# A change to a kernel

A Trainium2 kernel in raw Bass. Each change is traced through the code before it is run; then its result is given, and at the end why.

## The inputs

The reference program's inputs, by name, type and shape:

~~~text
x: float32 [6250, 32]
src: int32 [100000]
dst: int32 [100000]
edge_attr3_2x32: float32 [100000, 2, 32]
edge_attr_2: float32 [100000, 2]
edge_attr_3: float32 [100000, 3]
L0_gnn_W1a: float32 [32, 64]
L0_gnn_b1a: float32 [64]
L0_gnn_W2a: float32 [64, 64]
L0_gnn_b2a: float32 [64]
L0_gnn_W1b: float32 [64, 64]
L0_gnn_b1b: float32 [64]
L0_gnn_W2b: float32 [64, 32]
L0_gnn_b2b: float32 [32]
L1_gnn_W1: float32 [32, 32]
L1_gnn_b1: float32 [32]
L1_gnn_W2s: float32 [32, 64]
L1_gnn_b2s: float32 [64]
L1_gnn_W2d: float32 [32, 64]
L1_gnn_b2d: float32 [64]
L1_gnn_attn: float32 [1, 2, 32]
L2_gnn_weight: float32 [4, 4, 32, 32]
L3_gnn_stn1_w: float32 [125, 1, 64]
L3_gnn_stn1_b: float32 [64]
L3_gnn_stn2_w: float32 [125, 64, 64]
L3_gnn_stn2_b: float32 [64]
L3_gnn_stn3_w: float32 [64, 64]
L3_gnn_stn3_b: float32 [64]
L3_gnn_stn4_w: float32 [64, 3]
L3_gnn_stn4_b: float32 [3]
L3_gnn_conv_w: float32 [125, 32, 32]
L3_gnn_conv_b: float32 [32]
~~~

## The kernel

This version passes the check below. Parts that the changes do not touch are left out, as marked.

~~~python
from contextlib import ExitStack, contextmanager
import concourse.bass as bass
import concourse.mybir as mybir
import numpy as np
F32 = mybir.dt.float32
BF16 = mybir.dt.bfloat16
I32 = mybir.dt.int32
ALU = mybir.AluOpType
ACT = mybir.ActivationFunctionType
AX = mybir.AxisListType
N, E = 6250, 100000
D_IN, D_HID, HEADS = 32, 64, 2
K3 = 125
P = 128
NE = 784
PARTS = ((0, 80, 782), (80, 48, 780))
# ... lines 17 to 19 left out
KEYS = NB + 1
# ... lines 21 to 36 left out
class Phase:
    def __init__(self, nc):
        self.nc, self.made = nc, []
# ... lines 40 to 43 left out
    def sems(self, *names):
        return [self.sem(n) for n in names]
@contextmanager
def phase(nc):
    ph = Phase(nc)
    with ExitStack() as ctx:
        ph.ctx = ctx
        yield ph
    nc.clear_and_free_semaphores(ph.made)
    nc.all_engine_barrier()
class Chain:
    def __init__(self, eng, sem):
        self.eng, self.sem, self.n = eng, sem, 0
    def after(self, ins):
        ins.then_inc(self.sem, 1)
        self.n += 1
        self.eng.wait_ge(self.sem, self.n)
# ... lines 61 to 64 left out
    def until(self, n):
        self.eng.wait_ge(self.sem, n)
    def again(self):
        self.eng.sem_clear(self.sem)
        self.n = 0
class Landings:
    HALF = T // 2
    def __init__(self, ph, name, buffers):
        self.of = [ph.sems(f"{name}{b}a", f"{name}{b}b") for b in range(buffers)]
        self.seen = ph.sem("paced")
# ... lines 75 to 81 left out
    def wait(self, eng, b, groups):
        eng.wait_ge(self.of[b][0], groups * (16 * self.HALF))
        eng.sem_inc(self.seen, 1)
        eng.wait_ge(self.of[b][1], groups * (16 * self.HALF))
class Spare:
    WIDTH = 192
    def __init__(self, k, ph):
        self.of = sb(k, ph, "spare", [LO, T, self.WIDTH])
        self.cleared, self.seen = ph.sems("cleared", "spared")
# ... lines 91 to 100 left out
def sb(k, ph, name, shape, dt=F32):
    ctx = ph.ctx if ph is not None else k.ctx
    return ctx.enter_context(k.nc.sbuf_tensor(f"{name}_{k.nc.next_id()}", shape, dt))
def pb(k, ph, name, shape, dt=F32):
# ... lines 105 to 119 left out
def edge_loads(eng, to, of, width, sem):
    for first, count, each, edge in edge_parts():
        flat = of[edge * width:(edge + count * each) * width].rearrange("(p f) -> p f", p=count)
        eng.dma_start(to[first:first + count, 0:each * width], flat).then_inc(sem, 16)
# ... lines 124 to 138 left out
    return eng.snap(k.registers[eng.engine][t], min_val=0, max_val=NB - 1)
# ... lines 140 to 147 left out
class PsumColumns:
    def __init__(self, k, ph, rows=None):
        self.k = k
        self.rows = sb(k, ph, "rows", [LO, T, LO], BF16) if rows is None else rows
        self.of = pb(k, ph, "column16", [LO, LO, T], BF16)
        self.rowed, self.columned = ph.sems("rowed", "columned")
# ... lines 154 to 166 left out
def constants_phase(k, weights, x):
# ... lines 168 to 178 left out
    with phase(nc) as ph:
# ... lines 180 to 183 left out
        made, own, cleared, loaded = ph.sems("made", "own", "cleared", "loaded")
        with nc.Block() as block:
            @block.gpsimd
            def _(pool):
                nc.gpsimd.iota(col_i[:], pattern=[[1, LO]], base=0, channel_multiplier=0).then_inc(made, 1)
                nc.gpsimd.iota(lane_i[:], pattern=[[1, 1]], base=0, channel_multiplier=1).then_inc(made, 1)
                nc.gpsimd.iota(diff_i[:], pattern=[[1, LO]], base=0, channel_multiplier=-1).then_inc(made, 1)
# ... lines 191 to 205 left out
            def _(dve):
# ... lines 207 to 210 left out
                dve.wait_ge(made, 3)
# ... lines 212 to 222 left out
class TableWeights:
    WIDE, SLIM, TENT = K3 * D_HID, K3 * D_IN, 16 * D_IN
    def __init__(self, k, stn2_w, conv_w, tent_w):
        self.of = stn2_w, conv_w, tent_w
# ... lines 227 to 233 left out
    def load(self, eng, sem):
        stn2_w, conv_w, tent_w = self.of
        for n in range(2):
            to = self.raw_wide[n * D_HID:(n + 1) * D_HID, :]
            eng.dma_start(to.rearrange("p (k o) -> p k o", k=K3), stn2_w.rearrange("k i o -> i k o")).then_inc(sem, 16)
# ... lines 239 to 247 left out
    def parts(self, k, ph):
        self.thirds = sb(k, ph, "thirds", [LO, self.step * SPLIT_STEPS], BF16)
    STEPS = 4
# ... lines 251 to 260 left out
    def store_wide(self, eng, sem):
        eng.dma_start(self.wide, self.raw_wide[:]).then_inc(sem, 16)
    def store_slim(self, eng, sem):
        eng.dma_start(self.slim, self.thirds[:, 0:self.SLIM + self.TENT]).then_inc(sem, 16)
    STORES = 16 * 2
class Sorter:
# ... lines 267 to 273 left out
    def one_hots(self, k, dve, g, b, column=None):
        column = k.column[:, 0:KEYS] if column is None else column
        at = self.key[:, bass.ds(g * T, T), :].rearrange("p t a -> p (t a)")
        return dve.tensor_tensor(self.one[b][:].rearrange("p t (a h) -> p (t a) h", a=2),
                                 mid(column, 2 * T), last(at, KEYS), ALU.is_equal)
FILL = 26
FILLS = SLOTS // (LO * FILL)
def fill_rows(eng, rows, tile, sem, n, count=1):
    parts = rows.rearrange("(n p t) f -> n p (t f)", p=LO, t=FILL)[bass.ds(n, count)].rearrange("n p f -> p n f")
    of = tile[:].rearrange("p t f -> p (t f)")
    eng.dma_start(parts, mid(of, count)).then_inc(sem, 16)
def load_phase(k, s, src, dst, uv, uvw, s_rows):
    nc = k.nc
    with phase(nc) as ph:
# ... lines 288 to 293 left out
        loaded, own, drawn, filled, hot, counted, cleared, weighed = ph.sems(
# ... lines 295 to 354 left out
def starts_phase(k, s, lists):
    nc = k.nc
    rows = G
    with phase(nc) as ph:
# ... lines 359 to 364 left out
        numbered, own, ready, stored, loaded, cleared = ph.sems(
            "numbered", "own", "ready", "stored", "loaded", "cleared")
        with nc.Block() as block:
# ... lines 368 to 371 left out
            def _(dve):
# ... lines 373 to 380 left out
                for n in range(2):
                    at = slice(n * KEYS, (n + 1) * KEYS)
# ... lines 383 to 397 left out
            def _(sp):
                sp.wait_ge(ready, 1)
                for n in range(2):
                    sp.dma_start(lists[n].rearrange("(p t) -> p t", t=T), found_i[:, n, :]).then_inc(stored, 16)
                sp.wait_ge(stored, 32)
# ... lines 403 to 406 left out
def place_phase(k, s, carried, s_rows, d_rows):
    nc = k.nc
    pairs = NE // T // 2
    with phase(nc) as ph:
# ... lines 411 to 419 left out
        hot, ranked, own, placed, headed, seen, fetched, drawn, filled, split, stored = ph.sems(
            "hot", "ranked", "own", "placed", "headed", "seen", "fetched", "drawn", "filled", "split", "stored")
        brought = ph.sems("brought0", "brought1")
        scattered = Landings(ph, "scattered", 2)
        def at(x, b):
            return x[b][0:P, :, 0:4 * 2 * KEYS].rearrange("p c (t h) -> p c t h", t=4)
        spare = Spare(k, ph)
        with nc.Block() as block:
            @block.vector
            def _(dve):
# ... lines 430 to 435 left out
                with dve.Fori(0, pairs) as i:
                    c.again()
                    for b in range(2):
# ... lines 439 to 446 left out
                        c.after(dve.tensor_tensor(at(rank_p, b), at(rank_p, b), s.one[b][:].rearrange("p (c t) h -> p c t h", c=2), ALU.mult))
                        c.after(dve.tensor_reduce(slot[:].rearrange("p (c t) a -> p c (t a)", c=2),
                                                  at(rank_p, b).rearrange("p c t (a h) -> p c (t a) h", a=2), AX.X, ALU.add))
# ... lines 450 to 459 left out
            def _(pe):
                with pe.Fori(0, pairs) as i:
                    for b in range(2):
# ... lines 463 to 465 left out
                        def upon(half, first, count):
                            at = rank_p[b][0:P, half, (first - 4 * half) * 2 * KEYS:(first - 4 * half + count) * 2 * KEYS]
                            return at.rearrange("p (t h) -> p t h", t=count)
# ... lines 469 to 479 left out
            def _(act):
                def heads(i, b):
                    scattered.wait(act, b, i)
                    at8 = bass.ds((i * 2 + b) * T, T)
                    nc.scalar.copy(row_now[b][:, :, 0:7], s.head[:, at8, :]).then_inc(headed, 1)
                    nc.scalar.copy(row_now[b][:].bitcast(I32)[:, :, SRC:DST + 1], s.key_i[:, at8, :]).then_inc(headed, 1)
# ... lines 486 to 495 left out
            def _(sp):
# ... lines 497 to 508 left out
                k.table_w.store_wide(sp, stored)
# ... lines 510 to 514 left out
                k.table_w.store_slim(sp, stored)
                sp.wait_ge(stored, TableWeights.STORES)
# ... lines 517 to 540 left out
class Spline:
    WIDTH = 4 * 3 + 2 * 3 + 2 * 2 + 2
    def __init__(self, k, ph, count=T, room=None):
# ... lines 544 to 552 left out
    def cell(self, dve, c, at):
        frac, rest = self.side[:, :, 1, :], self.side[:, :, 0, :]
        c.after(dve.tensor_scalar(frac, at, 4.0, None, ALU.mult))
# ... lines 556 to 562 left out
        for scale, of, more in ((10.0, node, whole[:, :, 0]), (5.0, flat, whole[:, :, 1]), (3.0, flat, self.upper[:])):
# ... lines 564 to 608 left out
def turn_phase(k, s_rows, d_rows, h16, sums):
    nc = k.nc
    with phase(nc) as ph:
# ... lines 612 to 624 left out
        hot, based, own, turned, copied, widened, picked, joined, summed, ready, seen = ph.sems(
# ... lines 626 to 631 left out
        with nc.Block() as block:
# ... lines 633 to 707 left out
            def _(act):
                with act.Fori(0, QUADS) as i:
                    for b in range(4):
                        g = i * 4 + b
                        act.wait_ge(turned, g + 1)
                        nc.scalar.copy(turned_s[:], turned_p[:]).then_inc(copied, 1)
                        nc.scalar.copy(hot_s[b % 2][:], hot16[b % 2][:].rearrange("p l t -> p t l")).then_inc(widened, 1)
                        act.wait_ge(loaded[b], i * 16 + 16)
                        act.sem_inc(seen, 1)
                        nc.scalar.copy(k.head_s[:, tiles(g), NODE], row[b][:].bitcast(I32)[:, :, DST])
                        nc.scalar.copy(k.head_s[:, tiles(g), UV:SRC], row[b][:, :, UV:SRC])
                        act.wait_ge(picked, g + 1)
                        nc.scalar.copy(row[b][:].bitcast(BF16)[:, :, 2 * S_W:], feat_p[:, :, 0:3 * D_IN]).then_inc(joined, 1)
# ... lines 721 to 739 left out
def first_sum_phase(k, d_rows, dest):
    nc = k.nc
    with phase(nc) as ph:
# ... lines 743 to 748 left out
        hot, kept, summed, ready, seen, own = ph.sems("hot", "kept", "summed", "ready", "seen", "own")
        loaded = [ph.sem(f"loaded{b}") for b in range(4)]
        with nc.Block() as block:
# ... lines 752 to 775 left out
            def _(act):
                act.sem_inc(kept, 8)
                with act.Fori(0, QUADS) as i:
                    for b in range(4):
# ... lines 780 to 782 left out
                        nc.scalar.copy(k.lo_d[:, to], row[b][:, :, DLO]).then_inc(kept, 1)
                        nc.scalar.copy(k.src_d[:, to], row[b][:].bitcast(I32)[:, :, SRC]).then_inc(kept, 1)
# ... lines 785 to 800 left out
class Layer:
    def __init__(self, weights, biases, C, end=None):
        self.weights, self.biases, self.C, self.end = weights, biases, C, end
    def hold(self, k, ph, K, blocks, onwards):
        self.K, self.blocks, self.onwards, self.ways = K, blocks, onwards, blocks // onwards
        self.weight = sb(k, ph, "weight", [blocks * K, self.ways, onwards * self.C])
        across_nodes = self.end is not None
        self.bias = sb(k, ph, "bias", [onwards * self.C, 1] if across_nodes else [LO, self.C]) if self.biases else None
        self.loads = blocks * len(self.weights) + len(self.biases) * (onwards if across_nodes else 1)
    def clear(self, dve):
        return dve.memset(self.weight[:], 0.0)
    def load(self, eng, sem):
        for n in range(self.blocks):
            col = n % self.onwards * self.C
            for of in self.weights:
                to = self.weight[n * self.K:(n + 1) * self.K, n // self.onwards, col:col + of.shape[1]]
                eng.dma_start(to, of).then_inc(sem, 16)
                col += of.shape[1]
        col = 0
        for of in self.biases:
            width = of.shape[0]
            if self.end is None:
                eng.dma_start(self.bias[:, col:col + width], across(of)).then_inc(sem, 16)
            else:
                for n in range(self.onwards):
                    to = self.bias[n * self.C + col:n * self.C + col + width]
                    eng.dma_start(to, of.rearrange("(c a) -> c a", a=1), allow_slow_non_contiguous=True).then_inc(sem, 16)
            col += width
def dense_phase(k, src, K, layers, finish, behind=None, shelf=None):
    nc = k.nc
    S = len(layers) - 1
# ... lines 832 to 843 left out
    with phase(nc) as ph:
# ... lines 845 to 852 left out
        turned, back, taken, own, cleared, weighed, ready = ph.sems("turned", "back", "taken", "own", "cleared", "weighed", "ready")
        shelved, stored, storing = ph.sems("shelved", "stored", "storing")
        copied = [ph.sem(f"copied{s}") for s in range(S + 1)]
        made = [ph.sem(f"made{s}") for s in range(S)]
# ... lines 857 to 862 left out
        with nc.Block() as block:
            @block.sync
            def _(sp):
# ... lines 866 to 868 left out
                if shelf is not None:
                    table, of = shelf
                    rows = table.rearrange("(j p) f -> p j f", p=LO)
                    for n, (first, count) in enumerate(chunks):
                        sp.wait_ge(shelved, n + 1)
                        sp.sem_inc(storing, 1)
                        sp.dma_start(rows[:, first:first + count, :], of[:, first:first + count, :]).then_inc(stored, 16)
                    sp.wait_ge(stored, 16 * len(chunks))
            @block.tensor
            def _(pe):
                for step in range(len(chunks) + lags[-1]):
                    for s in range(S + 1, -1, -1):
# ... lines 881 to 885 left out
                        if s == 0:
                            if n >= 2:
                                pe.wait_ge(copied[0], n - 1)
                            for q, blocks in stacks(0, count):
                                of = src[:, first + q:first + q + blocks, :]
                                of = of.rearrange("p j f -> p (j f)") if blocks > 1 else src[:, first + q, :]
                                at = q // packs[0] * LO
                                m = nc.tensor.transpose(in_p[b][0:blocks * K, at:at + LO], of, k.ident[:])
# ... lines 894 to 902 left out
                        if s <= S:
# ... lines 904 to 909 left out
                            m.then_inc(made[s - 1], 1)
                        else:
                            if n >= 2:
                                pe.wait_ge(taken, n - 1)
                            for q, blocks in stacks(S, count):
                                at = q // packs[S] * LO
                                m = nc.tensor.matmul(out_p[b][:, q:q + blocks, :].rearrange("p j f -> p (j f)"),
                                                     of[0:blocks * layer.K, at:at + LO], layer.weight[0:blocks * layer.K, 0, 0:blocks * C_out],
# ... lines 918 to 920 left out
            def _(act):
                for step in range(len(chunks) + lags[-2] + 1):
                    for s in range(S, -1, -1):
# ... lines 924 to 928 left out
                        if s == 0:
                            act.wait_ge(turned, n + 1)
                            if n >= 2:
                                act.wait_ge(made[0] if S else back, n - 1)
                            nc.scalar.copy(stage[0][b][0:rows, 0:cols], in_p[b][0:rows, 0:cols]).then_inc(copied[0], 1)
# ... lines 934 to 937 left out
                        else:
# ... lines 939 to 941 left out
                            act.wait_ge(made[s - 1], n + 1)
                            if n >= 2:
                                act.wait_ge(made[s] if s < S else back, n - 1)
# ... lines 945 to 947 left out
            def _(dve):
# ... lines 949 to 952 left out
                def raised(s, n):
# ... lines 954 to 959 left out
                    dve.wait_ge(made[s - 1], n + 1)
                    if n >= 2:
                        dve.wait_ge(made[s] if s < S else back, n - 1)
# ... lines 963 to 995 left out
def copy_to(dest):
    def finish(dve, c, made, bias, first, count):
        to = dest[:, first:first + count, :]
        return dve.tensor_copy(to, made) if bias is None else dve.tensor_tensor(to, made, bias, ALU.add)
# ... lines 1000 to 1011 left out
def over_zero_to(dest):
    def finish(dve, c, made, bias, first, count):
        to = dest[:, first:first + count, :]
        c.after(dve.tensor_tensor(to, made, bias, ALU.add))
        return dve.tensor_scalar(to, to, 0.0, None, ALU.max)
    return finish
def add_to(dest):
    def finish(dve, c, made, bias, first, count):
        to = dest[:, first:first + count, :]
        c.after(dve.tensor_tensor(to, to, bias, ALU.add))
        return dve.tensor_tensor(to, to, made, ALU.add)
# ... lines 1023 to 1031 left out
def add_phase(k, dest, other):
    def body(dve, c, ph):
        dve.tensor_tensor(dest[:], dest[:], other[:], ALU.add)
    dve_phase(k, body)
def norm_phase(k, x, dest):
    nc = k.nc
    with phase(nc) as ph:
        mean, var, root = (sb(k, ph, n, [LO, NB]) for n in ("mean", "var", "root"))
        cent, sq = sb(k, ph, "cent", [LO, NB, D_IN]), sb(k, ph, "sq", [LO, NB, D_IN])
        own, ready, rooted = ph.sems("own", "ready", "rooted")
# ... lines 1042 to 1059 left out
def elu_phase(k, v, C, bias=None, degree=None):
    nc = k.nc
    with phase(nc) as ph:
        low, d = sb(k, ph, "low", [LO, NB, C]), sb(k, ph, "d", [LO, NB])
        own, ready, exped = ph.sems("own", "ready", "exped")
# ... lines 1065 to 1084 left out
class Table:
    STEPS = 4
    def __init__(self, k, ph, src, K, weights, C, rows, side, wide, piece, table, tail=None, shared=False, banks=5, zs=2):
        self.k, self.src, self.K, self.C, self.rows, self.side = k, src, K, C, rows, side
# ... lines 1089 to 1094 left out
        self.parts = len(self.counts)
        self.pieces = -(-self.parts // piece)
# ... lines 1097 to 1099 left out
        self.takers = [s % 2 if shared else 0 for s in range(2 * self.parts)]
# ... lines 1101 to 1111 left out
        self.taken, self.seen, self.flipped, self.copied, self.made, self.weighed = ph.sems(
            "taken", "seen", "flipped", "copied", "made", "weighed")
        self.ready, self.waited, self.asked = ph.sems("ready", "waited", "asked")
        self.out = ph.sems("out_scalar", "out_vector")
        self.stored = [ph.sem(f"stored{z}") for z in range(zs)]
# ... lines 1117 to 1119 left out
        for to, of in zip(self.weights, self.weights_of):
            sp.dma_start(to[:], of).then_inc(self.weighed, 16)
        sp.wait_ge(self.weighed, 16 * len(self.weights))
    def parts_of(self, h):
        return range(h * self.piece, min(self.parts, (h + 1) * self.piece))
    def rows_of(self, h):
        return sum(self.counts[q] for q in self.parts_of(h))
    def store(self, sp, g, b, i):
        cells, unit = self.cells, self.unit
        to = self.flat[:, bass.ds(g, 1), :].rearrange("p a (c r u) -> p (a c) r u", c=cells, r=self.rows)
        for h in range(self.pieces):
            nth, upto = b * self.pieces + h, b * self.parts + self.parts_of(h)[-1] + 1
            for e in sorted(set(self.takers)):
                sp.wait_ge(self.out[e], (i + 1) * self.of_pair(e) + self.of_pair(e, upto))
                sp.sem_inc(self.asked, 1)
            first, rows = self.starts[self.parts_of(h)[0]], self.rows_of(h)
            of = self.z[nth % self.zs][:, 0:rows * cells * unit].rearrange("p (c r u) -> p c r u", c=cells, r=rows)
            sp.dma_start(to[:, :, first:first + rows, :].rearrange("p c r u -> p c (r u)"),
                         of.rearrange("p c r u -> p c (r u)")).then_inc(self.stored[nth % self.zs], 16)
# ... lines 1139 to 1145 left out
        to, rest = self.now[b], self.rest[b][:]
# ... lines 1147 to 1154 left out
    def begin_copies(self, act):
        act.sem_inc(self.out[0], self.of_pair(0))
        act.wait_ge(self.flipped, 1)
        self.k.nc.scalar.copy(self.turned[0][:], self.turned_p[:, 0:len(self.stacks), :]).then_inc(self.copied, 1)
    def take(self, eng, copy, taker, g, b, i):
        C, side, unit, cells, wide = self.C, self.side, self.unit, self.cells, self.wide * self.C
        for h in range(self.pieces):
            nth = b * self.pieces + h
            mine = [q for q in self.parts_of(h) if self.takers[b * self.parts + q] == taker]
            if not mine:
                continue
            z, first, rows = self.z[nth % self.zs], self.starts[self.parts_of(h)[0]], self.rows_of(h)
            eng.wait_ge(self.stored[nth % self.zs], (i * (2 * self.pieces // self.zs) + nth // self.zs) * 16)
            eng.sem_inc(self.seen if taker == 0 else self.waited, 1)
            if self.tail is not None:
                to = window(z[:], wide, [(unit, cells * rows), (1, unit - wide)])
                copy(to, self.tail[:, bass.ds(g, 1), :].broadcast_to([LO, cells * rows, unit - wide]))
            for q in mine:
                r, n = self.starts[q] - first, self.counts[q]
                eng.wait_ge(self.made, g * self.parts + (q + 1))
                to = window(z[:], r * unit, [(rows * unit, cells), (unit, n), (1, wide)])
                of = window(self.made_p[(b * self.parts + q) % self.banks][:], 0, [(self.step * C, cells), (side * C, n), (1, wide)])
                copy(to, of).then_inc(self.out[taker], 1)
    def scalar(self, act, g, b, i, more=True):
        nc = self.k.nc
        if more:
            act.wait_ge(self.flipped, g + 2)
            nc.scalar.copy(self.turned[1 - b][:], self.turned_p[:, 0:len(self.stacks), :]).then_inc(self.copied, 1)
        self.take(act, nc.scalar.copy, 0, g, b, i)
# ... lines 1184 to 1192 left out
    def multiply(self, pe, g, b, i, parts):
        nc, banks, one, pair = self.k.nc, self.banks, self.side * self.C, 2 * self.parts
        if parts[0] == 0:
            pe.wait_ge(self.copied, g + 1)
            pe.sem_inc(self.ready, 1)
        for q in parts:
            s = b * self.parts + q
            had = s - banks if s >= banks else max(n for n in range(pair) if n % banks == s % banks)
            e = self.takers[had]
            pe.wait_ge(self.out[e], (i + 1 if s >= banks else i) * self.of_pair(e) + self.of_pair(e, had + 1))
            w, at = self.counts[q] * one, self.starts[q] * one
            for n, (stack, weight, rows) in enumerate(self.terms):
                m = nc.tensor.matmul(self.made_p[s % banks][:, 0:w], self.turned[b][0:rows, stack, :],
                                     weight[0:rows, at:at + w], start=n == 0, stop=n == len(self.terms) - 1)
            m.then_inc(self.made, 1)
    def finish(self, eng):
        whole = NB // 2 * (2 * self.pieces // self.zs)
        for z in range(self.zs):
            eng.wait_ge(self.stored[z], 16 * (whole + sum(n % self.zs == z for n in range(self.pieces))))
def table_phase(k, *args, **kw):
    with phase(k.nc) as ph:
# ... lines 1214 to 1217 left out
        with k.nc.Block() as block_:
# ... lines 1219 to 1223 left out
            def _(dve):
# ... lines 1225 to 1229 left out
                with dve.Fori(0, NB // 2 - 1) as i:
                    c.again()
                    for b in range(2):
                        dve.wait_ge(table.flipped, i * 2 + (b + 1))
                        table.three(dve, c, block(i * 2 + (b + 2)), b)
                        if shared:
                            table.take(dve, dve.tensor_copy, 1, i * 2 + b, b, i)
                dve.wait_ge(table.flipped, NB - 2)
                table.three(dve, c, table.src[:, NB - 1, :], 0)
                if shared:
                    for g in range(NB - 3, NB):
                        table.take(dve, dve.tensor_copy, 1, g, g % 2, g // 2)
# ... lines 1242 to 1248 left out
            @block_.tensor
            def _(pe):
                table.flip(pe, 0, 0)
                pe.wait_ge(table.weighed, 16 * len(table.weights))
                with pe.Fori(0, NB // 2) as i:
                    for b in range(2):
                        g = i * 2 + b
                        table.flip(pe, g + 1, 1 - b)
                        table.multiply(pe, g, b, i, range(table.parts))
                table.multiply(pe, NB - 1, 0, NB // 2, range(table.parts))
class PairTable:
# ... lines 1260 to 1266 stand in the diff
        self.unit, self.col = wide * C, 5 * C
        self.flat = table.rearrange("(j p c) f -> p j (c f)", j=NB, p=LO)
        self.weights_of = weights
        self.weights = sb(k, ph, "weights", [LO, self.PARTS * self.col])
        self.now = sb(k, ph, "now", [LO, 2, self.K])
        self.turned = sb(k, ph, "turned", [LO, LO])
        self.z = [sb(k, ph, "z", [LO, self.PIECE * self.cells * self.unit]) for _ in range(self.ZS)]
        self.turned_p = pb(k, ph, "turned_p", [LO, LO])
# ... lines 1275 to 1281 stand in the diff
    def pieces(self, blocks):
        return [(h, j) for h in range(self.PARTS // self.PIECE) for j in range(blocks)]
    def uses(self, z):
        return sum((2 * h + j) % self.ZS == z for h, j in self.pieces(2))
    def at(self, q, j, blocks):
        return q * blocks + j
    def store(self, sp, i, blocks=2):
# ... lines 1289 to 1295 stand in the diff
                         self.z[z][:].rearrange("p (c x) -> p c x", c=cells)).then_inc(self.stored[z], 16)
    def sync(self, sp):
        sp.dma_start(self.weights[:], self.weights_of).then_inc(self.weighed, 16)
        sp.wait_ge(self.weighed, 16)
        with sp.Fori(0, self.PAIRS) as i:
            self.store(sp, i)
        self.store(sp, self.PAIRS, 1)
        for z in range(self.ZS):
            last_one = sum((2 * h) % self.ZS == z for h in range(self.PARTS // self.PIECE))
            sp.wait_ge(self.stored[z], 16 * (self.PAIRS * self.uses(z) + last_one))
    def pair(self, dve, i):
# ... lines 1307 to 1311 left out
    def single_ahead(self, dve):
        dve.wait_ge(self.flipped, self.PAIRS)
        dve.sem_inc(self.seen, 1)
        dve.tensor_copy(self.now[:, 0, :], self.src[:, NB - 1, :]).then_inc(self.taken, 1)
    def flip(self, pe, i):
        pe.wait_ge(self.taken, i + 1)
        pe.sem_inc(self.ready, 1)
        pe.wait_ge(self.copied, i)
        of = self.now[:].rearrange("p a k -> p (a k)")
        self.k.nc.tensor.transpose(self.turned_p[:], of, self.k.ident[:]).then_inc(self.flipped, 1)
    def multiply(self, pe, i, parts, blocks=2):
        nc, K = self.k.nc, self.K
        if parts[0] == 0:
            pe.wait_ge(self.copied, i + 1)
            pe.sem_inc(self.ready, 1)
# ... lines 1327 to 1334 stand in the diff
    def turned_copy(self, act, i, blocks=2):
        act.wait_ge(self.flipped, i + 1)
        act.wait_ge(self.made, i * self.STEPS)
# ... lines 1338 to 1366 stand in the diff
        self.K, self.C = K, C
        self.table = dram(k, "corners", [NN * self.CELLS * 25 * self.WIDE, C])
    def making_pairs(self, h, weights):
        return h, weights, self.C, self.WIDE, self.table
    def making(self, h, weights):
        return h, self.K, weights, self.C, 25, 5, self.WIDE, 5 if self.C == D_HID else 3, self.table
AHEAD = 3
class Indices:
    def __init__(self, k, ph, of, buffers=4):
        self.of, self.ahead = of, buffers - 1
        self.now = [sb(k, ph, "now", [LO, T], I32) for _ in range(buffers)]
        self.ready, self.seen = ph.sem("indexed"), ph.sem("seen")
# ... lines 1379 to 1385 left out
        to, H = self.now[b][:, n * T // 2:(n + 1) * T // 2], T // 2
# ... lines 1387 to 1391 left out
def gather(pool, to, table, indices, i, b, gathered, half=None, spare=None):
# ... lines 1393 to 1402 left out
def second_sum_phase(k, table, dest, making):
    nc = k.nc
    with phase(nc) as ph:
# ... lines 1406 to 1409 left out
        hot, summed, own, seen, filed = ph.sems("hot", "summed", "own", "seen", "filed")
        gathered = Landings(ph, "gathered", 4)
        indices = Indices(k, ph, k.src_d)
        other = PairTable(k, ph, *making)
        spare = Spare(k, ph)
        with nc.Block() as block:
            @block.gpsimd
            def _(pool):
                spare.begin(pool)
                with pool.Fori(0, QUADS) as i:
                    for b in range(4):
                        pool.wait_ge(indices.ready, i * 4 + (b + 1))
                        pool.sem_inc(seen, 1)
                        gather(pool, got, table, indices, i, b, gathered, spare=spare)
            @block.vector
            def _(dve):
                c = Chain(dve, own)
# ... lines 1427 to 1433 stand in the diff
                    load_blocks(k, dve, k.of_dst, g - 1)
                    now = blocks_of(k, dve)
                    dve.wait_ge(summed, g + 1)
                    for t in range(T):
                        to = at_block(dest, now[t])
                        c.after(dve.tensor_tensor(to, to, sum_p[1 - b2][:, t, :], ALU.add))
                    indices.put(dve, g + 3, (b + 3) % 4)
                with dve.Fori(0, other.PAIRS - 1) as i:
                    c.again()
                    for b in range(4):
# ... lines 1444 to 1454 stand in the diff
                    to = at_block(dest, block_of(k, dve, t))
                    c.after(dve.tensor_tensor(to, to, sum_p[(G - 1) % 2][:, t, :], ALU.add))
            def sums(pe, i, b):
                g, b2 = i * 4 + b, b % 2
                pe.wait_ge(hot, g + 1)
                gathered.wait(pe, b, i + 1)
                for t in range(T):
                    for n in range(3):
                        m = nc.tensor.matmul(sum_p[b2][:, t, :], hot_d[b2][:, :, t], got[b][:, t, n * D_HID:(n + 1) * D_HID],
                                             start=n == 0, stop=n == 2)
                m.then_inc(summed, 1)
            @block.sync
            def _(sp):
                other.sync(sp)
            @block.tensor
            def _(pe):
                nc.tensor.matmul(sum_p[1][:].rearrange("p t f -> p (t f)"), k.zero16[:], zeros(k),
                                 start=True, stop=True).then_inc(summed, 1)
                other.flip(pe, 0)
                pe.wait_ge(other.weighed, 16)
                quarters = (0, 7, 13, 19, other.PARTS)
                with pe.Fori(0, other.PAIRS) as i:
                    for b in range(4):
                        other.multiply(pe, i, range(quarters[b], quarters[b + 1]))
                        if b == 3:
                            other.flip(pe, i + 1)
                        sums(pe, i, b)
                other.multiply(pe, other.PAIRS, range(other.PARTS), 1)
                for i in range(other.PAIRS, QUADS):
# ... lines 1484 to 1486 left out
            def _(act):
                act.dma_start(k.lod_by_lane.rearrange("(g p t) -> p g t", p=LO, t=T),
                              k.lo_d[:, 0:G * T].rearrange("p (g t) -> p g t", t=T)).then_inc(filed, 16)
                other.scalar(act)
                act.wait_ge(filed, 16)
def tent_phase(k, table, t16, dest):
    nc = k.nc
    W = 2 * D_IN + 4
    RING, NINE = 8, 9
    with phase(nc) as ph:
# ... lines 1497 to 1508 left out
        hot, based, crossed, widened, picked, taken, summed, own, stepped, seen = ph.sems(
# ... lines 1510 to 1518 left out
        rows = k.lo_rows.rearrange("(g x) -> g x", g=G)
# ... lines 1520 to 1524 left out
        with nc.Block() as block:
# ... lines 1526 to 1591 left out
            def _(act):
                def cross(g, quad, b8):
# ... lines 1594 to 1599 left out
                    steps.after(m)
                    nc.scalar.activation(to, to, ACT.Relu, bias=1.0, scale=-1.0).then_inc(crossed, 1)
                def group_of(g, b8):
                    act.wait_ge(hot, g + 1)
                    nc.scalar.copy(hot_s[b8 % 4][:], hot16[b8 % 4][:].rearrange("p l t -> p t l")).then_inc(widened, 1)
                steps = Chain(act, stepped)
# ... lines 1606 to 1608 left out
                with act.Fori(0, LAPS) as i:
                    steps.again()
# ... lines 1611 to 1616 left out
            def _(pe):
                def pick(quad, n):
                    pe.wait_ge(crossed, quad * 4 + 8)
                    pe.wait_ge(taken, quad + 1)
                    for b in range(4):
                        load_blocks(k, pe, k.of_src, quad * 4 + b)
                        now = blocks_of(k, pe)
                        for t in range(T):
                            at = (b * T + t) * NINE
                            m = nc.tensor.matmul(here_p[n][:, at:at + NINE], crossed_s[n * 4 + b][:, :, t],
# ... lines 1627 to 1652 left out
class Corners:
# ... lines 1654 to 1659 left out
    def some(self, g, part, at, dims):
        span = Convolution.SPAN
        return window(g[:], (part * self.PART * span + at) * self.C, dims)
    def part(self, dve, c, at, weights, msg, part):
        C, tile = self.C, (Convolution.SPAN * self.C, self.PART)
        now = slice(part * self.PART, (part + 1) * self.PART)
        for n in range(4):
            v = self.some(at, part, n // 2 * 15 + n % 2 * 3, [tile, (C, 2), (1, C)])
            m = dve.tensor_tensor(v, v, last(weights[:, now, 2 * n:2 * n + 2], C), ALU.mult)
        c.after(m)
        for a in range(2):
            to = self.some(at, part, a * 15, [tile, (3 * C, 2), (1, C)])
            m = dve.tensor_tensor(to, to, self.some(at, part, a * 15 + 1, [tile, (3 * C, 2), (1, C)]), ALU.add)
        c.after(m)
        return dve.tensor_tensor(msg[:, :, now], self.some(at, part, 0, [(15 * C, 2), tile, (1, C)]),
                                 self.some(at, part, 3, [(15 * C, 2), tile, (1, C)]), ALU.add)
    def weigh(self, dve, c, at, weights, prod):
        for n in range(4):
            m = dve.tensor_tensor(prod[:, :, 2 * n:2 * n + 2, :], self.corner(at, n // 2, n % 2, 0, 2),
# ... lines 1679 to 1682 left out
def spline_phase(k, conv, dest):
    nc = k.nc
    C = conv.C
    with phase(nc) as ph:
# ... lines 1687 to 1696 left out
        hot, based, weighed, widened, summed, own, seen = ph.sems("hot", "based", "weighed", "widened", "summed", "own", "seen")
# ... lines 1698 to 1701 left out
        with nc.Block() as block:
# ... lines 1703 to 1735 left out
            def _(act):
                with act.Fori(0, QUADS) as i:
                    for b in range(4):
                        g = i * 4 + b
                        act.wait_ge(based, g + 1)
                        nc.scalar.copy(weight[b % 2], k.spline_w[:, tiles(g), :]).then_inc(weighed, 1)
                        act.wait_ge(hot, g + 1)
                        nc.scalar.copy(hot_s[b][:], hot16[b][:].rearrange("p l t -> p t l")).then_inc(widened, 1)
# ... lines 1744 to 1759 left out
class Splits:
    STEPS = 4
    def __init__(self, k, ph, shape):
        self.rest, self.seen = sb(k, ph, "rest", shape), ph.sem("seen")
# ... lines 1764 to 1771 left out
def lanes_phase(k):
    nc = k.nc
    full, rest = G * T // LO, G * T % LO
    with phase(nc) as ph:
        lanes = sb(k, ph, "lanes", [LO, full + 1, LO], BF16)
        turned_p = pb(k, ph, "turned_p", [LO, full + 1, LO], BF16)
        turned, copied, filed = ph.sems("turned", "copied", "filed")
        with nc.Block() as block:
# ... lines 1780 to 1785 left out
            def _(act):
                act.wait_ge(turned, 1)
                nc.scalar.copy(lanes[:, 0:full, :], turned_p[:, 0:full, :]).then_inc(copied, 1)
                nc.scalar.copy(lanes[0:rest, full, :], turned_p[0:rest, full, :]).then_inc(copied, 1)
# ... lines 1790 to 1793 left out
def score_phase(k, table, feat, d_rows, a):
# ... lines 1795 to 1798 left out
    with phase(nc) as ph:
# ... lines 1800 to 1819 left out
        loaded, stored = ([ph.sem(f"{n}{b}") for b in range(4)] for n in ("loaded", "stored"))
# ... lines 1821 to 1824 left out
        rows, rows_by_lane = (x.rearrange("(g x) -> g x", g=G) for x in (k.lod_rows, k.lod_by_lane))
# ... lines 1826 to 1835 left out
        def over_quads(eng, step, end, again=None):
# ... lines 1837 to 1839 left out
            with eng.Fori(0, LAPS) as i:
# ... lines 1841 to 1847 left out
        with nc.Block() as block:
            @block.sync
            def _(sp):
# ... lines 1851 to 1863 left out
                def step(q, h, b):
# ... lines 1865 to 1878 left out
                    if fixed(q, 0, QUADS - 1):
                        sp.wait_ge(stored[b], q * 32 + 32)
# ... lines 1881 to 1901 left out
            def _(dve):
# ... lines 1903 to 1929 left out
                def maxima(g, count, b2):
# ... lines 1931 to 1933 left out
                    at = over[b2][:].rearrange("p l t h -> p (l t) h")
                    half = LO // 2
                    c.after(dve.scalar_tensor_tensor(at, last(apart[b2][:].rearrange("p l t -> p (l t)"), HEADS), -BIG, at, ALU.mult, ALU.add))
# ... lines 1937 to 2008 left out
            def _(act):
                def turn(g, b):
                    act.wait_ge(earlied, g * 16 + 16)
                    act.sem_inc(seen, 1)
                    steps.after(nc.scalar.activation(early[:], early[:], ACT.Abs, bias=k.lane[:], scale=-1.0))
                    nc.scalar.activation(turned_s[b][:], early[:], ACT.Relu, bias=1.0, scale=-1.0).then_inc(turned, 1)
                def cross(g, q, h, b):
# ... lines 2016 to 2018 left out
                    if fixed(q, 2, QUADS):
                        act.wait_ge(stored[b], q * 32 - 32)
# ... lines 2021 to 2025 left out
                def step(q, h, b):
# ... lines 2027 to 2035 left out
                    if fixed(q, 0, QUADS):
                        act.wait_ge(multiplied, g + 1)
                        act.sem_inc(seen, 1)
                        act.dma_start(group(a.prods, g), prod[b][:]).then_inc(stored[b], 16)
                        act.wait_ge(crossed, g + 1)
                        act.dma_start(group(a.turned, g), turned16[h * 4 + b][:]).then_inc(stored[b], 16)
                steps = Chain(act, stepped)
                for g in range(4):
                    turn(g, g)
                over_quads(act, step, QUADS + 2, steps.again)
                for b in range(4):
                    act.wait_ge(stored[b], QUADS * 32)
def factors_phase(k, lists, a):
    nc = k.nc
    M = G * T
    with phase(nc) as ph:
# ... lines 2052 to 2055 left out
        loaded, own, ready, exped, filed = ph.sems("loaded", "own", "ready", "exped", "filed")
# ... lines 2057 to 2104 left out
def message_phase(k, a, dest, conv, shift):
    nc = k.nc
    H, C = T * HEADS, conv.C
    with phase(nc) as ph:
# ... lines 2109 to 2118 left out
        picked, weighed, exped, based_d, summed_d, hot_made, own, fetched, seen = ph.sems(
# ... lines 2120 to 2128 left out
        hot, based_s, summed_s, asked, stepped = ph.sems("hot", "based_s", "summed_s", "asked", "stepped")
        asked_p, fetched_a = ph.sems("asked_p", "fetched_a")
# ... lines 2131 to 2138 left out
        with nc.Block() as block:
# ... lines 2140 to 2151 left out
            def _(pool):
                with pool.Fori(0, G // 2) as i:
                    for b in range(2):
                        def half(n):
                            pool.wait_ge(indices.ready, i * 4 + (2 * b + n + 1))
                            pool.sem_inc(asked, 1)
# ... lines 2158 to 2193 left out
            def _(dve):
                c = Chain(dve, own)
                def sums_and_softmax(g, b):
# ... lines 2197 to 2205 left out
                    made = c.step(dve.tensor_reduce(total[:], per_head(ex), AX.X, ALU.add))
                    c.until(added)
                    added = add(1)
                    c.until(made)
                    made = c.step(dve.reciprocal(total[:], total[:]))
                    c.until(added)
                    added = add(2)
                    c.until(made)
                    made = c.step(dve.tensor_tensor(per_head(ex), per_head(ex), last(total[:], D_IN), ALU.mult))
                    c.until(added)
                    added = add(3)
                    c.until(made)
# ... lines 2218 to 2258 left out
            def _(act):
                steps = Chain(act, stepped)
                def one_hots(g, b2):
                    act.wait_ge(summed_s, g)
                    act.sem_inc(fetched_a, 1)
                    nc.scalar.copy(lo_now[:, 0], k.lo_d[:, tiles(g)])
                    steps.after(nc.scalar.copy(lo_now[:, 1], k.lo_s[:, tiles(g)]))
# ... lines 2266 to 2277 left out
                with act.Fori(0, QUADS) as i:
                    steps.again()
                    for b in range(4):
# ... lines 2281 to 2285 left out
                        at = per_head(prod[b])
# ... lines 2287 to 2380 left out
def program(nc, x, src, dst, edge_attr3_2x32, edge_attr_2, edge_attr_3, W1a, b1a, W2a, b2a, W1b, b1b, W2b, b2b,
# ... lines 2382 to 2386 left out
    with ExitStack() as ctx:
# ... lines 2388 to 2438 left out
        with phase(nc) as ph:
            stored = ph.sem("stored")
            with nc.Block() as block:
                @block.sync
                def _(sp):
                    full = (NB - 1) * LO
                    sp.dma_start(out[0:full].rearrange("(j p) f -> p j f", p=LO), k.xs[:, 0:NB - 1, :]).then_inc(stored, 16)
                    sp.dma_start(out[full:N], k.xs[0:LAST, NB - 1, :]).then_inc(stored, 16)
                    sp.wait_ge(stored, 32)
# ... lines 2448 to 2467 left out
~~~

## The check

Each version is built for the chip and then run in the instruction-level simulator with its race detector on. The run must end, and the outputs must be finite and agree with the reference within bounds. A version can fail by a data race, a semaphore race, a deadlock, NaN or inf, wrong values, a read of memory that it has not written, or a refusal by the build. The simulator fills memory that was never written with NaN and refuses most reads of bytes that still belong to an earlier tile.

## Change 1, to the kernel above

~~~diff
--- before.py
+++ after.py
@@ -1260,7 +1260,6 @@
     PAIRS, PARTS = NB // 2, 25
     STEPS = 2 * PARTS
     BANKS, ZS, PIECE = 4, 4, 5
-    BEFORE = (48, 49, 46, 47)
     def __init__(self, k, ph, src, weights, C, wide, table):
         self.k, self.src, self.K, self.C = k, src, D_HID, C
         self.wide, self.cells = wide, 4 // (wide - 1)
@@ -1275,7 +1274,8 @@
         self.made_p = [pb(k, ph, f"made_p{n}", [LO, 512]) for n in range(self.BANKS)]
         self.taken, self.seen, self.flipped, self.copied, self.made, self.weighed = ph.sems(
             "taken", "seen", "flipped", "copied", "made", "weighed")
-        self.ready, self.waited, self.asked, self.out = ph.sems("ready", "waited", "asked", "out")
+        self.ready, self.waited, self.asked, self.looked = ph.sems("ready", "waited", "asked", "looked")
+        self.out = ph.sems("out0", "out1")
         self.stored = [ph.sem(f"stored{z}") for z in range(self.ZS)]
     def steps(self, blocks):
         return [(q, j) for q in range(self.PARTS) for j in range(blocks)]
@@ -1289,7 +1289,7 @@
         cells, unit, rows = self.cells, self.unit, self.PIECE
         for h, j in self.pieces(blocks):
             z = (2 * h + j) % self.ZS
-            sp.wait_ge(self.out, i * self.STEPS + (self.STEPS + self.at(h * rows + rows - 1, j, blocks) + 1))
+            sp.wait_ge(self.out[j], i * self.PARTS + (self.PARTS + h * rows + rows))
             sp.sem_inc(self.asked, 1)
             to = self.flat[:, bass.ds(i * 2 + j, 1), :].rearrange("p a (c r u) -> p (a c) r u", c=cells, r=self.PARTS)
             sp.dma_start(to[:, :, h * rows:h * rows + rows, :].rearrange("p c r u -> p c (r u)"),
@@ -1327,8 +1327,7 @@
         for q in parts:
             for j in range(blocks):
                 s = 2 * q + j
-                had = self.STEPS + self.at(q - 2, j, blocks) if q >= 2 else self.BEFORE[s]
-                pe.wait_ge(self.out, i * self.STEPS + (had + 1))
+                pe.wait_ge(self.out[j], i * self.PARTS + (self.PARTS + max(q - 1, 0)))
                 rows = slice(j * K, (j + 1) * K)
                 nc.tensor.matmul(self.made_p[s % self.BANKS][:, 0:self.col], self.turned[rows, :],
                                  self.weights[rows, q * self.col:(q + 1) * self.col], start=True, stop=True).then_inc(self.made, 1)
@@ -1338,29 +1337,33 @@
         act.sem_inc(self.waited, 1)
         rows = blocks * self.K
         self.k.nc.scalar.copy(self.turned[0:rows, :], self.turned_p[0:rows, :]).then_inc(self.copied, 1)
-    def take(self, act, i, blocks=2):
+    def take(self, eng, copy, seen, i, j, parts, blocks=2):
         C, cells, unit, rows = self.C, self.cells, self.unit, self.PIECE
-        for q, j in self.steps(blocks):
+        for q in parts:
             h, r = q // rows, q % rows
             n = 2 * h + j
             z = self.z[n % self.ZS]
             if r == 0:
-                act.wait_ge(self.stored[n % self.ZS], i * (16 * self.uses(n % self.ZS)) + 16 * (n // self.ZS))
-                act.sem_inc(self.waited, 1)
-            act.wait_ge(self.made, i * self.STEPS + (self.at(q, j, blocks) + 1))
+                eng.wait_ge(self.stored[n % self.ZS], i * (16 * self.uses(n % self.ZS)) + 16 * (n // self.ZS))
+                eng.sem_inc(seen, 1)
+            eng.wait_ge(self.made, i * self.STEPS + (self.at(q, j, blocks) + 1))
             to = window(z[:], r * unit, [(rows * unit, cells), (1, unit)])
             of = window(self.made_p[(2 * q + j) % self.BANKS][:], 0, [((self.wide - 1) * C, cells), (1, unit)])
-            self.k.nc.scalar.copy(to, of).then_inc(self.out, 1)
+            copy(to, of).then_inc(self.out[j], 1)
+    def odd(self, dve, i, parts):
+        self.take(dve, dve.tensor_copy, self.looked, i, 1, parts)
+    def even(self, act, i, blocks=2):
+        self.take(act, self.k.nc.scalar.copy, self.waited, i, 0, range(self.PARTS), blocks)
     def scalar(self, act):
-        act.sem_inc(self.out, self.STEPS)
+        act.sem_inc(self.out[0], self.PARTS)
         act.wait_ge(self.flipped, 1)
         self.k.nc.scalar.copy(self.turned[:], self.turned_p[:]).then_inc(self.copied, 1)
         with act.Fori(0, self.PAIRS - 1) as i:
-            self.take(act, i)
+            self.even(act, i)
             self.turned_copy(act, i + 1)
-        self.take(act, self.PAIRS - 1)
+        self.even(act, self.PAIRS - 1)
         self.turned_copy(act, self.PAIRS, 1)
-        self.take(act, self.PAIRS, 1)
+        self.even(act, self.PAIRS, 1)
 class Convolution:
     WIDE, SPAN, CELLS = 3, 20, 2
     def __init__(self, k, K, C):
@@ -1427,7 +1430,9 @@
                 fill_columns(k, dve, c, column16)
                 indices.first(dve)
                 other.pair(dve, 0)
+                dve.sem_inc(other.out[1], other.PARTS)
                 c.after(dve.memset(dest[:], 0.0))
+                quarters = (0, 7, 13, 19, other.PARTS)
                 def group_of(i, b):
                     g, b2 = i * 4 + b, b % 2
                     one_hot(dve, hot_d[b2][:], column16[:], k.lo_d[:, tiles(g)]).then_inc(hot, 1)
@@ -1444,11 +1449,14 @@
                         group_of(i, b)
                         if b == 1:
                             other.pair_ahead(dve, i)
+                        other.odd(dve, i, range(quarters[b], quarters[b + 1]))
                 for i in range(other.PAIRS - 1, QUADS):
                     for b in range(4):
                         group_of(i, b)
                         if i == other.PAIRS - 1 and b == 1:
                             other.single_ahead(dve)
+                        if i < other.PAIRS:
+                            other.odd(dve, i, range(quarters[b], quarters[b + 1]))
                 dve.wait_ge(summed, G + 1)
                 load_blocks(k, dve, k.of_dst, G - 1)
                 for t in range(T):
~~~

### Trace

1. The diff, hunk by hunk.
 - `BEFORE` is removed from `PairTable`.
 - `out` becomes two semaphores, `out0` and `out1`; `looked` is added.
 - `store`: the SP wait moves to `out[j]`, counted in `PARTS`.
 - `multiply`: the PE wait moves to `out[j]`.
 - `take` gains an engine, a copy, a parity `j` and parts; `odd` (vector) and `even` (scalar) call it, and `scalar` runs only `even`. This touches z, `made_p` and `stored`.
 - `second_sum_phase`: the vector engine seeds `out[1]` with 25, gets `quarters`, and calls `other.odd` after each `group_of`.

2. Names. `BEFORE[s]` was used only in the replaced `had` line. `out` is used in `store`, `multiply`, `take` and the two seeds, all indexed now. `steps` loses its caller in `take`, which is harmless. The printed lines build `PairTable` only in `second_sum_phase`, where `odd` is called.

3. PSUM bank reuse. Matmul s = 2q + j writes bank s % 4, so j = 0 uses banks 0 and 2, and j = 1 uses 1 and 3. Each bank is shared by q and q-2 of one parity. Is the earlier reading done before the overwrite? The line is `pe.wait_ge(self.out[j], i * self.PARTS + (self.PARTS + max(q - 1, 0)))`.
 - i = 0: q = 0 and 1 need 25, the seed; q = 2 needs 26, which is the copy of q = 0; q = 24 needs 48, which is q = 22.
 - i = 1: q = 0 and q = 1 need 50, so all 25 copies of pair 0 are done, q = 23 and 24 included.
 - i = 24, one block: 625 + max(q-1, 0) on `out[0]`, seed 25 plus 24·25 = 625.
 The counts cover every reuse. The increments ride on the copies, which the Trainium skill says fire at completion, and the scalar and vector queues are strict FIFO. Each `made_p` is 512 fp32, one whole bank, so the two readers never share a bank with each other or with an unwaited matmul.

4. Reading `made_p`. `at(q, j, blocks)` is q·blocks + j, and PE issues q outer, j inner. For q = 7, j = 1, i = 3 the wait is 150 + 16 = 166, the 16th matmul of pair 3. For the single block, i = 24, q = 24: 1200 + 25. Total made before is 24·50 = 1200. `made` has one incrementer, PE, whose matmuls complete in program order.

5. The z buffers. z = (2h + j) % 4: j = 0 gives 0, 2, 0, 2, 0 and j = 1 gives 1, 3, 1, 3, 1. Scalar and vector therefore never write the same z. Reuse wait: `uses` is 3 for z0 and z1, 2 for z2 and z3. For j = 1: h = 2 is n = 5, wait 48i + 16; h = 4 is n = 9, wait 48i + 32; h = 3 is n = 7, z3, wait 32i + 16. Each equals the stores already issued to that z, so the prior DMA has fully landed. A quarter may start in mid-piece (q = 7, 13, 19), where r is not 0 and no wait runs; the same engine passed that piece's wait at q = 5, 10 or 15 earlier. That closes.

6. The stores. SP waits for `out[j]` at 25i + 25 + 5h + 5. For i = 0, h = 0 that is 30: the fifth copy of that parity. For i = 23, h = 4: 625, all. For the single block, j = 0 only: 625 + 25 = 650, the seed plus 25·25. The final waits of `sync` are for z0 1152 + 48 and z1 1152, matching the stores.

7. Can the vector queue cycle with PE? Vector order for group g: `group_of`, perhaps `pair_ahead`, then `odd` of quarter b. `group_of` posts `hot` and waits for `summed` at g + 1. The initial zero matmul gives 1, so this needs sums(g-1). PE order is quarter b of `multiply`, then (b = 3) `flip`, then sums(g). Sums(g-1) precedes quarter b in PE order, so the vector engine reaches `odd` while PE is in that quarter. PE's sums(g) needs `hot` at g + 1, posted before `odd`. The gather of g needs an index put at group g-3. No cycle here.

8. The flips. `flip(i+1)` at b = 3 needs `taken` i + 2, from `pair_ahead` at b = 1, or `single_ahead` at i = 23, which needs `flipped` 24, done at the end of i = 22. Both come before `odd` of quarters 1 to 3. The body of `pair_ahead` is left out and unchanged. `turned_copy` of i + 1 waits for `made` at 50(i+1), which now also depends on vector copies; the last of those are issued in quarter 3 with no wait on that copy. PE's next quarter 0 waits for `copied`, and the vector engine's `group_of` of that group needs only sums already issued ahead of that wait.

9. SP in the cycle. SP stores (h, 0) then (h, 1). The vector engine at q = 10 needs z1 of h = 0 stored, which needs scalar and vector copies of q up to 4, already behind both engines. At q = 15, z3 needs h = 1, q up to 9, also behind. Scalar waiting on stored z0 likewise looks only back. Deadlock closes.

10. Loop edges. The hardware loop covers i = 0 to 22 and the Python loop i = 23 with `if i < other.PAIRS`, so `odd` runs 24 times, and quarters 0-6, 7-12, 13-18, 19-24 cover 25 parts. `even` runs 0 to 22, 23, then 24 with one block. Both match PE.

11. Semaphore races. `out[1]` is raised only by the vector engine: 25 from its queue, later 1 per copy. Could a copy's increment stand for the seed? A copy waits for `made`, and the first j = 1 matmul waits for the seed, so the order is fixed. `own` is cleared by `c.again()`, but the new copies never raise it; `looked` has one writer and no waiter.

12. Operands. `tensor_copy` takes an fp32 PSUM source and an fp32 SBUF target; the Trainium skill lets the vector engine read PSUM and write SBUF. With wide 3 and C 64, cells = 2, unit = 192, the source spans 128 + 192 = 320 columns, exactly `col`, all written by the matmul. Overlap is in the source only. Neighbouring vector instructions use `hot_d`, `dest`, `now` and index tiles, so no result is read unwaited.

13. Weighing. The riskiest new access is the vector engine's read of banks 1 and 3 against PE's next matmul there, closed by the `out[j]` wait of step 3. The new queue coupling closes in steps 7 to 9. What remains is the left-out bodies. A pass is forecast.

Verdict before the run: it passes the check (chance of passing: 88 in 100).

### Result

The version passed the check. It also gave the right result on a Trainium2 chip.

## Why change 1 passed

A near version failed with a data race:

~~~text
PsumBankConflict: PSUM bank conflict (core 0): PE WRITE(made_p1_4295) and the earlier DVE READ(made_p1_4295) both use PSUM bank 4, partitions 0-31, and nothing orders them: the earlier instruction is DVE instruction #4655 and engine PE is only synchronized with DVE instructions through #4654.
Prior Instruction I-5111 : DVE TensorCopy wait:S[made_4302]>=R[DVE_tmp_5108] out=[dt.float32@z_4290_set+768:[[1920, 128], [960, 2], [1, 192]]] in=[dt.float32@made_p1_4295_set:[[512, 128], [128, 2], [1, 192]]]  update:S[out1_4309]++1
[cut]
~~~

From that version to this one:

~~~diff
--- before.py
+++ after.py
@@ -1328,5 +1328,5 @@
             for j in range(blocks):
                 s = 2 * q + j
-                pe.wait_ge(self.out[j], i * self.PARTS + (self.PARTS + q - 1))
+                pe.wait_ge(self.out[j], i * self.PARTS + (self.PARTS + max(q - 1, 0)))
                 rows = slice(j * K, (j + 1) * K)
                 nc.tensor.matmul(self.made_p[s % self.BANKS][:, 0:self.col], self.turned[rows, :],
~~~

The riskiest place is the wrap from one pair to the next. Matmul q = 0 writes bank index s % 4 = j. The last user of that bank is q = 24 of the previous pair, since (48 + j) % 4 = j. So q = 0 must wait for all 25 earlier copies. `self.PARTS + max(q - 1, 0)` asks for 25i + 25, which is the seed plus every copy of pairs 0 to i-1. Each `made_p` tile is 512 fp32, one whole bank, so no two of them share a bank; inside a pair, where q reuses the bank of q - 2, the wait for q - 1 copies covers the reuse.

The near version wrote `self.PARTS + q - 1`, which at q = 0 is 25i + 24. That covers the copies only through q = 23. The message fits: the PE write to `made_p1` is synchronized through #4654, while the vector read is #4655, one short. Its output offset 768 is 4·192, so r = 4, the place of q = 24. From q = 1 on, the two forms agree.

For j = 0 the same shortfall was likely covered by `pe.wait_ge(self.copied, i + 1)`: `turned_copy` follows the `even` copies on the scalar queue, which a skill page calls strict FIFO. The vector copies have no such cover.

The rule, that two engines on one bank and quadrant must be ordered, stands in the skill page on PSUM and in the message. The near version on a chip: not run.

The trace in hindsight. The forecast was right. Step 3 decided it: at i = 1 "q = 0 and q = 1 need 50, so all 25 copies of pair 0 are done". Recounted, 25 + 25 = 50, and the near version's 49 at q = 0 is exactly the gap. The counts of steps 4 to 6 also hold: 166, 48i + 16, 650 and 1152 + 48. Step 8 leaned on the left-out body of `pair_ahead`; for this run the pass settles that no deadlock follows. The shape in step 12, two cells of 192 at stride 128, is confirmed by the message's access pattern.

To carry over. When a PSUM reader's semaphore is split per parity and moved to another engine, recount the wait at the first matmul of each round: it must cover the last copy of the round before from the same bank.
